# A change to a kernel

A Trainium2 kernel in raw Bass. Each change is traced through the code before it is run; then its result is given, and at the end why.

## The inputs

From the reference program:

~~~python
kernel_name = 'mk_conv_seq_d2_conv_nchw256_7ca1c2'
~~~

The reference program's inputs, by name, type and shape:

~~~text
x: float32 [4, 256, 64, 64]
L0_conv_w1: float32 [16, 256]
L0_conv_b1: float32 [16]
L1_conv_weights: float32 [256, 256, 3, 3]
L1_conv_gamma: float32 [256]
L1_conv_beta: float32 [256]
~~~

## The kernel

This version passes the check below. Parts that the changes do not touch are left out, as marked.

~~~python
from contextlib import ExitStack
import numpy as np
import concourse.bass as bass
from concourse import mybir
F32 = mybir.dt.float32
F32R = mybir.dt.float32r
BF16 = mybir.dt.bfloat16
I16 = mybir.dt.int16
ALU = mybir.AluOpType
ACT = mybir.ActivationFunctionType
AX = mybir.AxisListType
ds = bass.ds
NB, C, H, W = 4, 256, 64, 64
N = H * W
CT = C // 128
KF = 16
KE = 3 * KF
KS = KE + 2
S0 = 64
MT = N // 128
QC = 512
QT = QC // 128
CH = N // QC
NT = NB * CH
GM = 2
G = MT // GM
NG = NT * G
GW = GM * QC
SU = 2 * G
LAG = 24
RP = 3
SL = N // 512
FW = 512
FU = N // (2 * FW)
XP = 6
XB = 3
XG = MT // 4
DEN = 10.0
EPS = 1e-5
TAPS = 9
PW = W + 2
UR = 16
UN = H // UR
UP = UR // 2
VK = 4
VLEN = VK * CT * UP * PW
PADLEN = CT * (UR + 2) * PW
YX = VLEN - 3 * UR * W
def v_view(t):
    return t[:, 0:VLEN].rearrange("p (k c r w) -> p k c r w", k=VK, c=CT, w=PW)
def pad_view(t):
    return t[:, 0:PADLEN // 2].bitcast(BF16).rearrange("p (c r w) -> p c r w", c=CT, w=PW)
def load_x2(sp, x2d, b, to, sems):
    view = x2d.rearrange("(b t p n) -> b t p n", t=CT, p=128, n=N)
    per = UR * W
    for k in range(UN):
        for c in range(CT):
            sp.dma_start(to[:, c, k * per:(k + 1) * per], view[b, c, :, k * per:(k + 1) * per]
                         ).then_inc(sems[k], 16)
def sign_unit(nc, act, b, u, r, r_in, due, pads, signed, tiles=range(CT)):
    lo, hi = max(u * UR - 1, 0), min((u + 1) * UR + 1, H)
    for k in range(lo // UR, (hi - 1) // UR + 1):
        act.wait_ge(r_in[k], due)
    row = lo - (u * UR - 1)
    for c in tiles:
        nc.scalar.activation(pads[u % 2][:, c, row:row + hi - lo, 1:1 + W],
                             r[:, c, lo * W:hi * W].rearrange("p (h w) -> p h w", w=W),
                             ACT.Sign).then_inc(signed, 1)
def transform_unit(nc, pad, v, v_done):
    d = [pad[:, :, k:k + 2 * UP - 1:2, :] for k in range(4)]
    nc.gpsimd.tensor_tensor(v[:, 0], d[0], d[2], ALU.subtract)
    nc.gpsimd.tensor_tensor(v[:, 1], d[1], d[2], ALU.add)
    nc.gpsimd.tensor_tensor(v[:, 2], d[2], d[1], ALU.subtract)
    nc.gpsimd.tensor_tensor(v[:, 3], d[1], d[3], ALU.subtract).then_inc(v_done, 1)
def attention(nc, x, xt, w1r, cols, wn, wt, rd, x2d, T0, shared):
    xn, An, Bn, fw, tab, wk, al, sems = shared
    w_in, w_signed, wk_done, al_done, r0_in, pad_zero, signed, v_done, x2_stored = sems
    pads = [pad_view(fw), pad_view(tab)]
    V = [v_view(An), v_view(Bn)]
    sw = [xn[:, c, TAPS * C:TAPS * C * 3 // 2].bitcast(BF16).rearrange("p (t o) -> p t o", o=C) for c in range(CT)]
    with ExitStack() as ctx:
        def sb(name, shape, dt):
            return ctx.enter_context(nc.sbuf_tensor(name, shape, dt))
        def ps(name, shape, dt=F32):
            return ctx.enter_context(nc.psum_tensor(name, shape, dt))
        def sem(name):
            return ctx.enter_context(nc.semaphore(name))
        T = [T0, sb("T1", [128, N], F32R)]
        U = [sb(f"U{k}", [128, QC], F32R) for k in range(2)]
        xh = sb("xh", [128, MT, C], F32R)
        xl = sb("xl", [128, MT, C], F32R)
        P = sb("P", [128, 2, GW], F32)
        Ph = sb("Ph", [128, RP, GW], F32R)
        Pl = sb("Pl", [128, RP, GW], F32R)
        xres = sb("xres", [128, 2, CT, QC], F32)
        tc = sb("tc", [128, CT, QC], F32)
        R = sb("R", [128, QC], F32)
        tb = sb("tb", [128, CT, QC], F32)
        sr = sb("sr", [128, 32], F32)
        sh = sb("sh", [128, QT], F32R)
        rows_t = sb("rows_t", [128, 32], F32)
        nb = sb("nb", [128, 2, SU], F32)
        bsum = sb("bsum", [128, 2, SU], F32)
        dd = sb("dd", [128, SU], F32)
        wg = sb("wg", [128, SU], F32)
        wd = sb("wd", [128, SU], F32)
        negm = sb("negm", [128, QT], F32)
        den = sb("den", [128, QT], F32)
        col = sb("col", [128, 2], F32)
        Fp = [xn[:, 1, k * FW:(k + 1) * FW] for k in range(2)]
        f1 = [xn[:, 1, (2 + k) * FW:(3 + k) * FW] for k in range(2)]
        hl = [xn[:, 1, (4 + k) * FW:(5 + k) * FW] for k in range(2)]
        w1s = xn[:, 1, 6 * FW:6 * FW + CT * 64].rearrange("p (c k) -> p c k", c=CT)
        xp = [t[:, k * 2048:(k + 1) * 2048].bitcast(F32).rearrange("p (c n) -> p c n", c=CT)
              for t in (An, Bn) for k in range(2)]
        xp += [t[:, 0:1024].rearrange("p (c n) -> p c n", c=CT) for t in (fw, tab)]
        landed = [wk[:, :, :, :, :].rearrange("p c k x o -> p (c k x o)")[
            :, m * 8 * C:(m + 1) * 8 * C].bitcast(F32).rearrange("p (k c) -> p k c", k=4) for m in range(XB)]
        acc_t = [ps(f"acct_{c}", [128, QC]) for c in range(CT)]
        accb = ps("accb", [128, CT * QC])
        acc_b = [accb[:, c * QC:(c + 1) * QC] for c in range(CT)]
        ee = ps("ee", [128, GW])
        scw = ps("scw", [128, GW])
        sc = [scw[:, k * 512:(k + 1) * 512] for k in range(2)]
        wide = [scw, ee, accb]
        w1_in = sem("w1_in")
        col_in = sem("col_in")
        fill_done = sem("fill_done")
        xp_in = [sem(f"xp_in{k}") for k in range(XP)]
        f_filled = sem("f_filled")
        fp_done = sem("fp_done")
        f1_done = sem("f1_done")
        hl_done = sem("hl_done")
        ts_in = [sem(f"ts_in{k}") for k in range(2)]
        te_in = [sem(f"te_in{k}") for k in range(2)]
        us_in = [sem(f"us_in{k}") for k in range(2)]
        ue_in = [sem(f"ue_in{k}") for k in range(2)]
        row_in = sem("row_in")
        s_done = sem("s_done")
        nmax_done = sem("nmax_done")
        bsum_done = sem("bsum_done")
        negm_done = sem("negm_done")
        dd_done = sem("dd_done")
        wg_done = sem("wg_done")
        wd_done = sem("wd_done")
        den_done = sem("den_done")
        shift_h = sem("shift_h")
# ... lines 148 to 155 left out
        e_done = sem("e_done")
        p_done = sem("p_done")
        ph_done = sem("ph_done")
        pl_done = sem("pl_done")
# ... lines 160 to 166 left out
        outer_done = sem("outer_done")
        inner_done = sem("inner_done")
        PA = G * (NT - 1)
        UH = LAG - 2
        def unit_count(v):
            return v + 1 - UH if v >= 2 * UH else v // 2 + 1
        def unit_at(v):
            t, w = divmod(v, SU)
            pair, half = divmod(w, 2)
            j, i = divmod(pair, QT)
            return t, 2 * j + half, i
        HEAD_F = {0: (0, 1, 2), 4: (3,)}
        HEAD_HL = {0: (0, 1), 2: (2,), 4: (3,)}
        steps = [divmod(n, G) for n in range(-LAG, NG)]
        xb = x.rearrange("(b t p n) -> b p t n", t=CT, p=128, n=N)
        def projected(t, g):
            b, q = divmod(t, CH)
            if t >= 0 and b < NB - 1 and 1 <= q <= FU and g == 5:
                return (b + 1) * FU + q - 1
            return None
        def part_groups(t):
            if t == NT - 1:
                return (1, 2, 3, 4, 5, 6)
            if t % CH == 0:
                return (2, 5, 8, 11, 12, 13)
            if t % CH == CH - 1:
                return (1, 2, 3, 6, 9, 12)
            return (1, 3, 5, 7, 12, 13)
        def split_at(t, g):
            b, q = divmod(t, CH)
            if t < 0 or q not in (0, CH - 1):
                return None
            n = g + (G if q == 0 else 0) - 3
            nxt = b if q == 0 else b + 1
            if n % 3 == 2 or not 0 <= n // 3 < XG or not 0 < nxt < NB:
                return None
            return 2 * (nxt * XG + n // 3) + n % 3
        block = ctx.enter_context(nc.Block())
        @block.sync
        def _(sp):
            def load_piece(s):
                if s >= XP:
                    sp.wait_ge(f_filled, 2 * ((s - XP) // 2 + 1))
                b, sl = divmod(s, SL)
                sp.dma_start(xp[s % XP], xb[b, :, :, sl * 512:(sl + 1) * 512]).then_inc(xp_in[s % XP], 16)
            def load_xt(m):
                if m >= XB:
                    sp.wait_ge(xl_done, 2 * (m - XB + 1))
                at = m * (4 * 128 * C)
                sp.dma_start(landed[m % XB].rearrange("p k c -> p (k c)"),
                             xt[at:at + 4 * 128 * C].rearrange("(p n) -> p n", p=128)).then_inc(xt_in[m % XB], 16)
            def load_res(t):
                b, q = divmod(t, CH)
                if t >= 2:
                    sp.wait_ge(x2_stored, 16 * (t - 1))
                sp.dma_start(xres[:, t % 2], xb[b, :, :, q * QC:(q + 1) * QC]).then_inc(xres_in[t % 2], 16)
            def f_rows(s):
                b, k = divmod(s, FU)
                if b >= 2:
                    sp.wait_ge(e_done, (b - 1) * CH * G)
                sp.wait_ge(hl_done, s + 1)
                for base, landed_in in ((S0, ts_in), (0, te_in)):
                    for j in range(2):
                        at = (2 * k + j) * 512
                        sp.dma_start(T[b % 2][base:base + KS, at:at + 512].bitcast(F32),
                                     hl[s % 2][j * S0:j * S0 + KS, :]).then_inc(landed_in[s % 2], 16)
            def scan_rows(t):
# ... lines 234 to 239 left out
                if t >= 2:
                    sp.wait_ge(s_done, unit_count(SU * (t - 1) - 1))
                    sp.wait_ge(ue_in[t % 2], 16 * (t // 2))
                if t < 2:
                    src, row, s = hl[0], t * S0, slice(0, QC)
                else:
                    src, row, s = T[b % 2].bitcast(F32), S0, slice(q * QC, (q + 1) * QC)
                for to, at in ((0, 0), (1, 2), (2, 1)):
                    sp.dma_start(U[t % 2][S0 + to * KF:S0 + (to + 1) * KF, :].bitcast(F32),
                                 src[row + at * KF:row + (at + 1) * KF, s]).then_inc(us_in[t % 2], 16)
            def energy_rows(t):
                sp.wait_ge(us_in[t % 2], 48 * (t // 2 + 1))
                if t >= 2:
                    sp.wait_ge(e_done, G * (t - 1))
                sp.dma_start(U[t % 2][0:KE, :].bitcast(F32), U[t % 2][S0:S0 + KE, :].bitcast(F32)).then_inc(ue_in[t % 2], 16)
            def shift_rows(t):
                sp.wait_ge(row_done, t + 1)
                for j in range(4):
                    sp.dma_start(U[t % 2][KE:KS, :].bitcast(F32).rearrange("k (i c) -> k i c", i=QT)[
                        :, :, j * 32:(j + 1) * 32], rows_t[j * 32:j * 32 + 2 * QT, :]).then_inc(row_in, 16)
                if t >= 1:
                    sp.wait_ge(r_in, 16 * t)
                for j in range(4):
                    sp.dma_start(rd.rearrange("(i c) -> i c", i=QT)[:, j * 32:(j + 1) * 32],
                                 rows_t[j * 32 + 2 * QT:j * 32 + 3 * QT, :]).then_inc(rd_out, 16)
            def load_r(t):
                sp.wait_ge(rd_out, 64 * (t + 1))
                if t >= 1:
                    sp.wait_ge(top_done, CT * t)
                    sp.wait_ge(scaled, CT * t)
                sp.dma_start(R[:], rd.rearrange("(o n) -> o n", o=1).to_broadcast([128, QC])).then_inc(r_in, 16)
            def store_x2(t):
                b, q = divmod(t, CH)
                sp.wait_ge(x2_done, CT * (t + 1))
                sp.dma_start(x2d.rearrange("(b t p n) -> b p t n", t=CT, p=128, n=N)[b, :, :, q * QC:(q + 1) * QC],
                             xres[:, t % 2]).then_inc(x2_stored, 16)
            sp.dma_start(w1s, w1r.rearrange("(t p) k -> p t k", p=128)).then_inc(w1_in, 16)
            load_piece(0)
# ... lines 278 to 289 left out
            load_res(0)
            for t in range(-1, NT):
                b, q = divmod(t, CH)
                for g in range(G):
                    if g == 1 and 0 <= t + 1 < NT:
                        energy_rows(t + 1)
                    if t == -1 and g in (2, 4, 6, 8, 10):
# ... lines 297 to 320 left out
                    if t == NT - 3 and g == 13:
                        for c in range(CT):
                            sp.dma_start(xn[:, c, 0:TAPS * C], wt[c]).then_inc(w_in, 16)
                    if t == NT - 2 and g == 12:
                        sp.wait_ge(w_signed, CT)
                        for c in range(CT):
                            sp.dma_start(xn[:, c, 0:TAPS * C], wn[c]).then_inc(w_in, 16)
                    if t == NT - 1 and g == 2:
                        sp.wait_ge(al_done, CT)
                        sp.wait_ge(wk_done, 1)
                        sp.wait_ge(row_in, 64 * NT)
                        load_x2(sp, x2d, 0, xn, r0_in)
            store_x2(NT - 2)
            store_x2(NT - 1)
        @block.tensor
        def _(pe):
            held = [None]
            def project(s, bank):
                for k in range(2 * s, 2 * s + 2):
                    pe.wait_ge(xp_in[k % XP], 16 * (k // XP + 1))
                for c in range(CT):
                    for j in range(2):
                        mm = pe.matmul(bank[j * S0:(j + 1) * S0, 0:512], w1s[:, c, :], xp[(2 * s + j) % XP][:, c, :],
                                       start=c == 0, stop=c == CT - 1)
                        if c == CT - 1:
                            mm.then_inc(f_filled, 1)
            def energy(e, k):
                t, g = divmod(e, G)
                b = t // CH
                m = g * GM + k
                return pe.matmul(ee[:, k * QC:(k + 1) * QC], T[b % 2][0:KS, m * 128:(m + 1) * 128],
                                 U[t % 2][0:KS, :], start=True, stop=True)
            def scan(v):
                t, j, i = unit_at(v)
                if v // 2 >= UH + 1:
                    pe.wait_ge(bsum_done, unit_count(v - 2))
                elif v % 2 == 0:
                    pe.wait_ge(bsum_done, (UH - 1) // 3 * 3 + 1)
                pe.matmul(sc[v % 2], U[t % 2][S0:S0 + KE, i * 128:(i + 1) * 128],
                          T[t // CH % 2][S0:S0 + KE, j * 512:(j + 1) * 512], start=True, stop=True).then_inc(s_done, 1)
            def scan_wide(u):
                t, j, i = unit_at(2 * u)
                if u >= 3:
                    pe.wait_ge(bsum_done, u - 2)
                for k in range(2):
                    mm = pe.matmul(wide[u % 3][:, k * 512:(k + 1) * 512],
                                   U[t % 2][S0:S0 + KE, i * 128:(i + 1) * 128],
                                   T[t // CH % 2][S0:S0 + KE, (j + k) * 512:(j + k + 1) * 512], start=True, stop=True)
                mm.then_inc(s_done, 1)
            def attend(t, g, c, i, half):
                k, w, p = ((0, xh, Ph), (0, xl, Ph), (1, xh, Ph), (1, xl, Ph), (0, xh, Pl), (1, xh, Pl))[i]
                s = (t * G + g) % RP
                rows = slice(half * 64, (half + 1) * 64)
                to = (acc_t, acc_b)[half][c]
                return pe.matmul(to[:, :], w[rows, g * GM + k, c * 128:(c + 1) * 128], p[rows, s, k * QC:(k + 1) * QC],
                                 start=g == 0 and i == 0, stop=g == G - 1 and i == 5)
            pe.wait_ge(w1_in, 16)
            for t, g in steps:
# ... lines 379 to 381 left out
                for s in HEAD_F.get(u, ()):
                    if s >= 2:
                        pe.wait_ge(fp_done, s - 1)
                    project(s, acc_t[s % 2])
                if 0 <= e < NG:
                    if e > 0:
                        pe.wait_ge(p_done, e)
                    else:
                        pe.wait_ge(bsum_done, (UH - 2) // 3 * 3 + 2)
                    if e % (G * CH) == 0:
                        for k in range(2):
# ... lines 393 to 396 left out
                    if e % G == 0:
                        pe.wait_ge(ue_in[e // G % 2], 16 * (e // G // 2 + 1))
                        pe.wait_ge(row_in, 64 * (e // G + 1))
                if u < NG:
                    if u % G == 0:
                        pe.wait_ge(us_in[u // G % 2], 48 * (u // G // 2 + 1))
                    if u < G and u % 4 == 0:
                        pe.wait_ge(ts_in[u // 4 % 2], 32 * (u // 8 + 1))
                    elif u % (G * CH) == 0:
                        for k in range(2):
                            pe.wait_ge(ts_in[k], 32 * (u // (G * CH) + 1) * FU // 2)
                if 0 <= e < NG:
                    energy(e, 0)
                if u < UH:
                    scan_wide(u)
                elif u < NG:
                    scan(2 * u)
                if 0 <= e < NG:
                    energy(e, 1).then_inc(e_done, 1)
                if n >= 0:
                    if n < PA:
                        pe.wait_ge(ph_done, n + 1)
                    else:
                        pe.wait_ge(p_done, n + 1)
                    pe.wait_ge(xl_done, 2 * b * XG + g + 1)
                for c in range(CT):
                    if n >= 0:
                        if g == 0 and t > 0:
                            pe.wait_ge(top_done, CT * (t - 1) + c + 1)
                            pe.wait_ge(bot_done, CT * (t - 1) + c + 1)
                        if n == 0 and c == 0:
                            pe.wait_ge(fp_done, FU)
                            pe.wait_ge(bsum_done, (UH - 3) // 3 * 3 + 3)
                        for i in range(6):
                            if c == 0 and i == 4:
                                pe.wait_ge(pl_done, n + 1)
                            bot = attend(t, g, c, i, 1)
                            top = attend(t, g, c, i, 0)
                            if i == 5 and c == 0 and g == G - 1:
                                bot.then_inc(acc_done, 1)
                                top.then_inc(acc_done, 1)
                            if i == 5 and c == CT - 1:
                                bot.then_inc(av_done, 1)
                                top.then_inc(av_done, 1)
                    if c == 0 and UH <= u < NG:
                        scan(2 * u + 1)
                    if c == 0 and projected(t, g) is not None:
                        pe.wait_ge(p_done, e + 1)
                        project(projected(t, g), ee)
                        held[0] = (fp_done, projected(t, g) + 1)
        @block.scalar
        def _(act):
            def exps(e):
                act.wait_ge(e_done, e + 1)
                if e >= 2:
                    act.wait_ge(pl_done, e - 1)
                mm = nc.scalar.activation(P[:, e % 2, :], ee[:], ACT.Exp)
                if e < PA:
                    mm.then_inc(p_done, 1)
                else:
                    act.wait_ge(av_done, 2 * (e - RP + 1))
                    nc.scalar.activation(Ph[:, e % RP, :], ee[:], ACT.Exp).then_inc(p_done, 1)
            def block_sum(v, to):
                t, j, i = unit_at(v)
                w = j * QT + i
                act.wait_ge(nmax_done, unit_count(v))
                nc.scalar.activation(to, to, ACT.Exp, bias=nb[:, t % 2, w:w + 1],
                                     accum_out=bsum[:, t % 2, w:w + 1]).then_inc(bsum_done, 1)
            def copy_bottom(t, c):
                if c == 0:
                    act.wait_ge(acc_done, 2 * (t + 1))
                else:
                    act.wait_ge(av_done, 2 * G * (t + 1))
                if t > 0:
                    act.wait_ge(x2_done, CT * (t - 1) + c + 1)
                nc.scalar.copy(tb[:, c, :], acc_b[c][:]).then_inc(bot_done, 1)
            def copy_f(s, bank):
                act.wait_ge(f_filled, 2 * (s + 1))
                if s >= 2:
                    act.wait_ge(hl_done, s - 1)
                nc.scalar.activation(Fp[s % 2][0:S0 + KS, :], bank[0:S0 + KS, 0:512], ACT.Identity,
                                     bias=col[0:S0 + KS, 0:1]).then_inc(fp_done, 1)
# ... lines 479 to 481 left out
            for t, g in steps:
# ... lines 483 to 486 left out
                if g == 0 and t >= 1:
                    copy_bottom(t - 1, 1)
                if 0 <= e < NG:
                    exps(e)
                if u < UH:
                    block_sum(2 * u, wide[u % 3][:])
                elif u < NG:
                    block_sum(2 * u, sc[0])
                if g == G - 1 and 0 <= t < NT - 1:
                    copy_bottom(t, 0)
                if UH <= u < NG:
                    block_sum(2 * u + 1, sc[1])
                if g == 8 and 0 <= t + 1 < NT:
                    act.wait_ge(dd_done, t + 2)
                    nc.scalar.activation(wg[:], dd[:], ACT.Exp).then_inc(wg_done, 1)
                if projected(t, g) is not None:
                    copy_f(projected(t, g), ee)
                h = split_at(t, g)
                if h is not None:
# ... lines 506 to 509 left out
                    nc.scalar.copy(xh[:, 2 * k:2 * k + 2, :], landed[m % XB][:, 2 * p:2 * p + 2, :]).then_inc(xh_done, 1)
                if t == NT - 2 and g in (8, 10):
                    c = g // 2 - 4
                    act.wait_ge(w_in, 16 * CT)
                    nc.scalar.activation(sw[c].rearrange("p t o -> p (t o)"), xn[:, c, 0:TAPS * C],
                                         ACT.Sign).then_inc(w_signed, 1)
                if t == NT - 1 and 7 <= g < 11:
                    k, c = divmod(g - 7, CT)
                    act.wait_ge(pad_zero, 2)
                    sign_unit(nc, act, 0, k, xn, r0_in, 32, pads, signed, (c,))
        @block.vector
        def _(dve):
# ... lines 522 to 534 left out
            def block_max(v, of):
                t, j, i = unit_at(v)
                w = j * QT + i
                dve.wait_ge(s_done, unit_count(v))
                nc.vector.tensor_reduce(nb[:, t % 2, w:w + 1], of, AX.X, ALU.max,
                                        negate=True).then_inc(nmax_done, 1)
            def lower(e):
                if e < PA:
                    dve.wait_ge(ph_done, e + 1)
                else:
                    dve.wait_ge(p_done, e + 1)
                if e >= RP:
                    dve.wait_ge(av_done, 2 * (e - RP + 1))
                nc.vector.tensor_tensor(Pl[:, e % RP, :], P[:, e % 2, :], Ph[:, e % RP, :].bitcast(F32),
                                        ALU.subtract).then_inc(pl_done, 1)
            def scale_top(t, c):
                dve.wait_ge(r_in, 16 * (t + 1))
                if c == 0:
                    dve.wait_ge(acc_done, 2 * (t + 1))
                else:
                    dve.wait_ge(av_done, 2 * G * (t + 1))
                if t > 0:
                    dve.wait_ge(joined, CT * (t - 1) + c + 1)
                nc.vector.tensor_tensor(tc[:, c, :], acc_t[c][:], R[:], ALU.mult).then_inc(top_done, 1)
            def finish(c):
                t = NT - 1
                d = CT * t + c
                scale_top(t, c)
# ... lines 563 to 571 left out
            def row_max(t):
                dve.wait_ge(nmax_done, unit_count(SU * (t + 1) - 1))
                if t > 0:
                    dve.wait_ge(stat_done, t)
                nc.vector.tensor_reduce(negm[:], nb[:, t % 2, :].rearrange("p (j i) -> p i j", i=QT), AX.X,
                                        ALU.min).then_inc(negm_done, 1)
                dve.wait_ge(negm_done, t + 1)
                nc.vector.tensor_copy(sh[:], negm[:]).then_inc(shift_h, 1)
                nc.vector.tensor_tensor(dd[:].rearrange("p (j i) -> p j i", i=QT),
                                        negm[:].rearrange("p (o i) -> p o i", o=1).to_broadcast([128, SL, QT]),
                                        nb[:, t % 2, :].rearrange("p (j i) -> p j i", i=QT),
                                        ALU.subtract).then_inc(dd_done, 1)
            def row_weights(t):
                dve.wait_ge(wg_done, t + 1)
                dve.wait_ge(bsum_done, unit_count(SU * (t + 1) - 1))
                nc.vector.scalar_tensor_tensor(wd[:], wg[:], DEN, bsum[:, t % 2, :], ALU.mult, ALU.mult
                                               ).then_inc(wd_done, 1)
                if t > 0:
                    dve.wait_ge(row_done, t)
                dve.wait_ge(shift_h, t + 1)
                nc.vector.tensor_copy(sr[:, 0:QT], sh[:].bitcast(F32))
                nc.vector.tensor_tensor(sr[:, QT:2 * QT], negm[:], sh[:].bitcast(F32), ALU.subtract)
            def row_sum(t):
                dve.wait_ge(wd_done, t + 1)
                nc.vector.tensor_reduce(den[:], wd[:].rearrange("p (j i) -> p i j", i=QT), AX.X,
                                        ALU.add).then_inc(den_done, 1)
                dve.wait_ge(den_done, t + 1)
                nc.vector.reciprocal(sr[:, 2 * QT:3 * QT], den[:]).then_inc(stat_done, 1)
                dve.wait_ge(stat_done, t + 1)
                if t > 0:
                    dve.wait_ge(row_in, 64 * t)
                    dve.wait_ge(rd_out, 64 * t)
                nc.vector.transpose(rows_t[:], sr[:]).then_inc(row_done, 1)
            def make_weights(c, part):
                rows = [sw[c][:, 3 * k:3 * k + 3, :] for k in range(3)]
                if part == 0:
                    dve.wait_ge(w_signed, c + 1)
                    dve.wait_ge(xl_done, 2 * NB * XG)
                    nc.vector.tensor_copy(wk[:, c, 0, :, :], rows[0])
                    nc.vector.tensor_copy(wk[:, c, 3, :, :], rows[2])
                    nc.vector.tensor_tensor(wk[:, c, 1, :, :], rows[0], rows[2], ALU.add).then_inc(outer_done, 1)
                if part == 1:
                    dve.wait_ge(outer_done, c + 1)
                    nc.vector.tensor_tensor(wk[:, c, 2, :, :], wk[:, c, 1, :, :], rows[1],
                                            ALU.subtract).then_inc(inner_done, 1)
                if part == 2:
                    dve.wait_ge(inner_done, c + 1)
                    last = nc.vector.tensor_tensor(wk[:, c, 1, :, :], wk[:, c, 1, :, :], rows[1], ALU.add)
                    if c == CT - 1:
                        last.then_inc(wk_done, 1)
            dve.wait_ge(col_in, 16)
            dve.wait_ge(fill_done, 3)
            for t, g in steps:
# ... lines 625 to 630 left out
                if u < UH:
                    block_max(2 * u, wide[u % 3][:])
                elif u < NG:
                    block_max(2 * u, sc[0])
                if 0 <= e - 1 < NG:
                    lower(e - 1)
                if g == G - 1 and 0 <= t < NT - 1:
                    scale_top(t, 0)
                if g == G - 1 and t == NT - 1:
                    finish(0)
                if UH <= u < NG:
                    block_max(2 * u + 1, sc[1])
                if g == 7 and 0 <= t + 1 < NT:
                    row_max(t + 1)
                if g == 9 and 0 <= t + 1 < NT:
                    row_weights(t + 1)
                if g == 10 and 0 <= t + 1 < NT:
                    row_sum(t + 1)
                if projected(t, g) is not None:
                    split_f(projected(t, g))
                if t == NT - 2 and 9 <= g < 9 + 3 * CT:
                    make_weights(*divmod(g - 9, 3))
                if t == NT - 1 and g in (0, 1):
                    dve.wait_ge(w_in, 16 * 2 * CT)
                    c = g
                    nc.vector.tensor_reduce(al[:, c:c + 1], xn[:, c, 0:TAPS * C], AX.X, ALU.add,
                                            apply_absolute_value=True).then_inc(al_done, 1)
            finish(1)
        @block.gpsimd
        def _(pool):
            nc.gpsimd.memset(sr[:], 0.0).then_inc(fill_done, 1)
            nc.gpsimd.memset(nb[:], 1e30).then_inc(fill_done, 1)
            nc.gpsimd.memset(bsum[:], 0.0).then_inc(fill_done, 1)
            def lower_x(h):
                m, p = divmod(h, 2)
                k = h % (2 * XG)
                tiles = slice(2 * k, 2 * k + 2)
                if m < XG:
                    pool.wait_ge(xt_in[m % XB], 16 * (m // XB + 1))
                    nc.gpsimd.tensor_copy(xh[:, tiles, :], landed[m % XB][:, 2 * p:2 * p + 2, :]).then_inc(xh_done, 1)
                pool.wait_ge(xh_done, h + 1)
                nc.gpsimd.tensor_tensor(xl[:, tiles, :], landed[m % XB][:, 2 * p:2 * p + 2, :],
                                        xh[:, tiles, :].bitcast(F32), ALU.subtract).then_inc(xl_done, 1)
            def round_p(e):
                pool.wait_ge(p_done, e + 1)
                if e >= RP:
                    pool.wait_ge(av_done, 2 * (e - RP + 1))
                nc.gpsimd.tensor_copy(Ph[:, e % RP, :], P[:, e % 2, :]).then_inc(ph_done, 1)
            def scale_bottom(t, c):
                pool.wait_ge(r_in, 16 * (t + 1))
                pool.wait_ge(bot_done, CT * t + c + 1)
                nc.gpsimd.tensor_tensor(tb[:, c, :], tb[:, c, :], R[:], ALU.mult).then_inc(scaled, 1)
            def join(t, c):
                pool.wait_ge(scaled, CT * t + c + 1)
                pool.wait_ge(top_done, CT * t + c + 1)
                nc.gpsimd.tensor_tensor(tb[:, c, :], tb[:, c, :], tc[:, c, :], ALU.add).then_inc(joined, 1)
            def add_x(t, c):
                pool.wait_ge(joined, CT * t + c + 1)
                pool.wait_ge(xres_in[t % 2], 16 * (t // 2 + 1))
                nc.gpsimd.tensor_tensor(xres[:, t % 2, c, :], tb[:, c, :], xres[:, t % 2, c, :],
                                        ALU.add).then_inc(x2_done, 1)
            for h in range(2 * XG):
                lower_x(h)
            for t, g in steps:
                n = t * G + g
                e = n + 2
                if 0 <= e < PA:
                    round_p(e)
                part = None
                if t >= 1 and g in part_groups(t):
                    part = part_groups(t).index(g)
                if part in (0, 1):
                    scale_bottom(t - 1, part)
                if part in (2, 4):
                    join(t - 1, part // 4)
                if part in (3, 5):
                    add_x(t - 1, part // 5)
                h = split_at(*divmod(n - 1, G))
                if h is not None:
                    lower_x(h)
                if t == NT - 2 and g == 4:
                    pool.wait_ge(f_filled, 2 * NB * FU)
                    for k in range(2):
                        nc.gpsimd.memset((fw, tab)[k][:], 0.0).then_inc(pad_zero, 1)
                if t == NT - 1 and g in (9, 12):
                    k = g // 3 - 3
                    pool.wait_ge(signed, CT * (k + 1))
                    transform_unit(nc, pads[k], V[k], v_done)
def convolution(nc, gb, x2d, out, shared):
    SLOT = (0, 1, 2, 0)
    PIECE = UR * W
    NU = NB * UN
    xn, An, Bn, fw, tab, wk, al, sems = shared
    w_in, w_signed, wk_done, al_done, r0_in, pad_zero, signed, v_done, x2_stored = sems
    pads = [pad_view(fw), pad_view(tab)]
    wk_flat = wk[:, :, :, :, :].rearrange("p c k x o -> p (c k x o)")
    spare = [fw[:, 0:PIECE], tab[:, 0:PIECE]]
    homes = [t[:, m * 2 * PIECE:(m + 1) * 2 * PIECE].bitcast(F32) for t in (Bn, An, wk_flat) for m in range(2)] + spare
    with ExitStack() as ctx:
        def sb(name, shape, dt):
            return ctx.enter_context(nc.sbuf_tensor(name, shape, dt))
        def sem(name):
            return ctx.enter_context(nc.semaphore(name))
        xr = [xn, sb("xr1", [128, CT, N], F32), sb("xr2", [128, CT, N], F32)]
        Yv = sb("Yv", [128, CT * NB * N + YX], I16)
        Y = [Yv[:, o * NB * N:(o + 1) * NB * N] for o in range(CT)]
        late = CT * NB * N - 3 * PIECE
        V = [v_view(An), v_view(Bn), v_view(Yv[:, late:late + VLEN].bitcast(BF16))]
        m1 = sb("m1", [128, CT, UP * W], I16)
        plus = sb("plus", [128, UP * W], I16)
        minus = sb("minus", [128, UP * W], I16)
        none = sb("none", [128, CT, 1, PW], BF16)
        g2 = sb("g2", [128, 4], F32)
        st = sb("st", [128, CT, NU * 2, 6], F32)
        mv = sb("mv", [128, CT, 2], F32)
        sm = sb("sm", [128, 12, CT], F32)
        eps = sb("eps", [128, 1], F32)
        pm = [[ctx.enter_context(nc.psum_tensor(f"pm{o}_{k}", [128, UP * W], F32)) for k in range(VK)]
              for o in range(CT)]
        g_in = sem("g_in")
        r_in = [r0_in] + [[sem(f"r_in{slot}_{k}") for k in range(UN)] for slot in (1, 2)]
        m_filled = sem("conv_filled")
        m1_done = sem("m1_done")
        half_done = sem("half_done")
        y_done = sem("y_done")
        edge_done = sem("edge_done")
        none_done = sem("none_done")
        stats_done = sem("stats_done")
        eps_done = sem("eps_done")
        step = sem("step")
        aggregated = sem("aggregated")
        root_in = sem("root_in")
        root_done = sem("root_done")
        coef_done = sem("coef_done")
        home_in = [sem(f"home_in{h}") for h in range(2 * UN)]
        shift_added = sem("shift_added")
        r_dve = sem("r_dve")
        r_pool = sem("r_pool")
        stored = sem("stored")
        block = ctx.enter_context(nc.Block())
        SM = (lambda k, c: sm[:, k, c:c + 1])
        places = [(U, o) for U in range(NU - 3) for o in range(CT)]
        places += [(NU - 3, 0), (NU - 2, 0), (NU - 1, 0), (NU - 2, 1), (NU - 3, 1), (NU - 1, 1)]
        NP = len(places)
        LAST0 = NP - 4
        ORDER = (1, 2, 0, 3)
# ... lines 777 to 783 left out
        EARLY = 7
        POOLED = (0, 2, 3, 5, 6)
        @block.sync
        def _(sp):
            sp.dma_start(g2[:], gb).then_inc(g_in, 16)
            load_x2(sp, x2d, 1, xr[1], r_in[1])
            load_x2(sp, x2d, 2, xr[2], r_in[2])
            sp.wait_ge(signed, CT * UN)
            sp.wait_ge(x2_stored, 16 * NT)
            load_x2(sp, x2d, 3, xr[0], r_in[0])
            view = x2d.rearrange("(b t p n) -> b t p n", t=CT, p=128, n=N)
            def load_home(h):
                c, k = divmod(h, UN)
                sp.dma_start(homes[h], view[0, c, :, k * PIECE:(k + 1) * PIECE]).then_inc(home_in[h], 16)
            for n, (b, c, k, r) in enumerate(pieces):
                if n == 4:
                    sp.wait_ge(m_filled, (NP - 1) * VK)
                    load_home(0)
                    load_home(1)
                if n == 7:
                    sp.wait_ge(m_filled, NP * VK)
                    sp.wait_ge(r_pool, len(POOLED))
                    for h in range(2, 2 * UN):
                        load_home(h)
                if n in POOLED:
                    sp.wait_ge(r_pool, POOLED.index(n) + 1)
                else:
                    sp.wait_ge(r_dve, n + 1 - sum(m < n for m in POOLED))
                sp.dma_start(out[b, c * 128:(c + 1) * 128, k * PIECE:(k + 1) * PIECE], r).then_inc(stored, 16)
            sp.wait_ge(stored, 16 * len(pieces))
        @block.gpsimd
        def _(pool):
            nc.gpsimd.memset(none[:], 0.0).then_inc(none_done, 1)
            pool.wait_ge(none_done, 1)
            edges = 0
            for U in range(2, NU):
                u = U % UN
                if U == 2:
                    pool.wait_ge(x2_stored, 16 * NT)
                if U >= 3:
                    pool.wait_ge(m_filled, (U - 2) * (VK * CT))
                if u in (0, UN - 1):
                    pool.wait_ge(v_done, U - 1)
                if u == 0:
                    nc.gpsimd.tensor_tensor(pads[0][:, :, 0:1, :], none[:], none[:], ALU.add).then_inc(edge_done, 1)
                    edges += 1
                    pool.wait_ge(edge_done, edges)
                if u == UN - 1:
                    nc.gpsimd.tensor_tensor(pads[1][:, :, UR + 1:UR + 2, :], none[:], none[:],
                                            ALU.add).then_inc(edge_done, 1)
                    edges += 1
                    pool.wait_ge(edge_done, edges)
                pool.wait_ge(signed, U * CT + CT)
                transform_unit(nc, pads[u % 2], V[U % 3], v_done)
            for j, n in enumerate(POOLED):
                b, c, k, r = pieces[n]
                pool.wait_ge(shift_added, n + 1)
                pool.wait_ge(r_in[SLOT[b]][k], 64 if b == 3 else 32)
                nc.gpsimd.tensor_tensor(r, spare[j % 2], r, ALU.add).then_inc(r_pool, 1)
        @block.scalar
        def _(act):
            def copy_m(i):
                act.wait_ge(m_filled, VK * i + 1)
                if i >= 2:
                    act.wait_ge(half_done, 2 * (i - 1))
                nc.scalar.copy(m1[:, i % 2, :], pm[i % 2][1][:]).then_inc(m1_done, 1)
            def root(c):
                act.wait_ge(root_in, c + 1)
                nc.scalar.activation(SM(3, c), SM(2, c), ACT.Sqrt, bias=eps[:]).then_inc(root_done, 1)
            def add_shift(n):
                b, c, k, r = pieces[n]
                act.wait_ge(coef_done, c + 1)
                if n in POOLED:
                    j = POOLED.index(n)
                    act.wait_ge(v_done, NU)
                    if j >= 2:
                        act.wait_ge(r_pool, j - 1)
                    nc.scalar.activation(spare[j % 2], Y[c][:, b * N + k * PIECE:b * N + (k + 1) * PIECE], ACT.Identity,
                                         bias=SM(9, c), scale=SM(7, c)).then_inc(shift_added, 1)
                    return
                if b:
                    act.wait_ge(r_in[SLOT[b]][k], 64 if b == 3 else 32)
                else:
                    act.wait_ge(home_in[c * UN + k], 16)
                nc.scalar.activation(r, r, ACT.Identity, bias=SM(9, c)).then_inc(shift_added, 1)
            for i, (U, o) in enumerate(places):
                S = i // CT + 2
                if i % CT == 0 and S < NU:
                    b, u = divmod(S, UN)
                    act.wait_ge(v_done, S - 1)
                    sign_unit(nc, act, b, u, xr[SLOT[b]], r_in[SLOT[b]], 64 if b == 3 else 32, pads, signed)
                copy_m(i)
                if i == LAST0 + 1:
                    root(0)
                    for n in range(3):
                        add_shift(n)
                if i == LAST0 + 2:
                    for n in range(3, 6):
                        add_shift(n)
                if i == LAST0 + 3:
                    for n in range(6, 9):
                        add_shift(n)
            root(1)
            for n in range(9, len(pieces)):
                add_shift(n)
        @block.tensor
        def _(pe):
            pe.wait_ge(wk_done, 1)
            for i, (U, o) in enumerate(places):
                pe.wait_ge(v_done, U + 1)
                if i >= 2:
                    pe.wait_ge(y_done, i - 1)
                for k in ORDER:
                    for c in range(CT):
                        for dx in range(3):
                            mm = pe.matmul(pm[i % 2][k][:], wk[:, c, k, dx, o * 128:(o + 1) * 128],
                                           V[U % 3][:, k, c, :, dx:dx + W],
                                           start=c == 0 and dx == 0, stop=c == CT - 1 and dx == 2)
                    mm.then_inc(m_filled, 1)
        @block.vector
        def _(dve):
            nc.vector.memset(eps[:], EPS).then_inc(eps_done, 1)
            dve.wait_ge(al_done, CT)
            dve.wait_ge(g_in, 16)
            dve.wait_ge(eps_done, 1)
            count = [0]
            def then(ins):
                count[0] += 1
                ins.then_inc(step, 1)
                dve.wait_ge(step, count[0])
            then(nc.vector.tensor_scalar(sm[:, 0, :], al[:], 1.0 / (C * TAPS), None, ALU.mult))
            then(nc.vector.tensor_tensor(sm[:, 1, :], sm[:, 0, :], sm[:, 0, :], ALU.mult))
            then(nc.vector.tensor_tensor(sm[:, 5, :], sm[:, 0, :], g2[:, 0:2], ALU.mult))
            def output(i):
                U, o = places[i]
                p = pm[i % 2]
                rows = Y[o][:, U * PIECE:(U + 1) * PIECE].rearrange("p (r two w) -> p r two w", two=2, w=W)
                dve.wait_ge(m1_done, i + 1)
                dve.wait_ge(m_filled, i * VK + 2)
                nc.vector.tensor_tensor(plus[:], p[2][:], m1[:, i % 2, :], ALU.add).then_inc(half_done, 1)
                nc.vector.tensor_tensor(minus[:], m1[:, i % 2, :], p[2][:], ALU.subtract).then_inc(half_done, 1)
                dve.wait_ge(half_done, 2 * i + 2)
                dve.wait_ge(m_filled, i * VK + 3)
                nc.vector.scalar_tensor_tensor(
                    rows[:, :, 0, :], plus[:].rearrange("p (r w) -> p r w", w=W), 0.5,
                    p[0][:].rearrange("p (r w) -> p r w", w=W), ALU.mult, ALU.add)
                dve.wait_ge(m_filled, i * VK + 4)
                nc.vector.scalar_tensor_tensor(
                    rows[:, :, 1, :], minus[:].rearrange("p (r w) -> p r w", w=W), 0.5,
                    p[3][:].rearrange("p (r w) -> p r w", w=W), ALU.mult, ALU.subtract).then_inc(y_done, 1)
                dve.wait_ge(y_done, i + 1)
                for k in range(2):
                    at = U * PIECE + k * 512
                    nc.vector.bn_stats(st[:, o, U * 2 + k, :], Y[o][:, at:at + 512]).then_inc(stats_done, 1)
            def coefficients(c, seen):
                dve.wait_ge(stats_done, seen)
                nc.vector.bn_aggr(mv[:, c, :], st[:, c, :, :].rearrange("p a s -> p (a s)")).then_inc(aggregated, 1)
                dve.wait_ge(aggregated, c + 1)
                nc.vector.tensor_tensor(SM(2, c), SM(1, c), mv[:, c, 1:2], ALU.mult).then_inc(root_in, 1)
                dve.wait_ge(root_done, c + 1)
                then(nc.vector.reciprocal(SM(4, c), SM(3, c)))
                then(nc.vector.tensor_tensor(SM(7, c), SM(5, c), SM(4, c), ALU.mult))
                then(nc.vector.tensor_tensor(SM(8, c), SM(7, c), mv[:, c, 0:1], ALU.mult))
                nc.vector.tensor_tensor(SM(9, c), g2[:, 2 + c:3 + c], SM(8, c), ALU.subtract).then_inc(coef_done, 1)
            def scale_add(n):
                b, c, k, r = pieces[n]
                dve.wait_ge(shift_added, n + 1)
                nc.vector.scalar_tensor_tensor(r, Y[c][:, b * N + k * PIECE:b * N + (k + 1) * PIECE],
                                               SM(7, c), r, ALU.mult, ALU.add).then_inc(r_dve, 1)
            for i in range(NP):
                output(i)
                if i == LAST0:
                    coefficients(0, 2 * (LAST0 + 1))
                if i == LAST0 + 1:
                    scale_add(1)
                if i == LAST0 + 2:
                    scale_add(4)
            coefficients(1, 2 * NP)
            for n in range(EARLY, len(pieces)):
                scale_add(n)
def build(nc, x, xt, w1r, cols, wn, wt, gb, rd, x2d, out):
    with ExitStack() as ctx:
        def sb(name, shape, dt):
            return ctx.enter_context(nc.sbuf_tensor(name, shape, dt))
        def sem(name):
            return ctx.enter_context(nc.semaphore(name))
        with nc.sbuf_tensor("T0", [128, N], F32R) as T0:
            pass
        xn = sb("xn", [128, CT, N], F32)
        An = sb("An", [128, VLEN], BF16)
        Bn = sb("Bn", [128, VLEN], BF16)
        fw = sb("fw", [128, PADLEN // 2], F32)
        tab = sb("tab", [128, PADLEN // 2], F32)
        wk = sb("wk", [128, CT, VK, 3, C], BF16)
        al = sb("al", [128, CT], F32)
        sems = (sem("w_in"), sem("w_signed"), sem("wk_done"), sem("al_done"),
                [sem(f"r_in0_{k}") for k in range(UN)], sem("pad_zero"), sem("signed"), sem("v_done"),
                sem("x2_stored"))
        shared = (xn, An, Bn, fw, tab, wk, al, sems)
        attention(nc, x, xt, w1r, cols, wn, wt, rd, x2d, T0, shared)
        convolution(nc, gb, x2d, out, shared)
def kernel(x, L0_conv_w1, L0_conv_b1, L1_conv_weights, L1_conv_gamma, L1_conv_beta):
    import concourse.bacc as bacc
    from concourse.bass_utils import run_bass_kernel_spmd as run
    f32 = np.float32
    w1, b1, w = (np.asarray(a) for a in (L0_conv_w1, L0_conv_b1, L1_conv_weights))
    w1r = np.zeros((C, 64), f32)
    cols = np.zeros((128, 2), f32)
    for r, low in enumerate((0, 1, 0)):
        w1r[:, r * KF:(r + 1) * KF] = w1.T
        for base in (0, S0):
            rows = slice(base + r * KF, base + (r + 1) * KF)
            cols[rows, 0] = b1
            cols[rows, 1] = -1.0 if low else 0.0
            cols[base + KE:base + KS, 0] = 1.0
    gb = np.concatenate([np.asarray(a).reshape(CT, 128).T for a in (L1_conv_gamma, L1_conv_beta)], axis=1)
    arrays = {
        "x": np.ascontiguousarray(np.asarray(x).reshape(-1)),
        "xt": np.ascontiguousarray(np.asarray(x).reshape(NB, C, XG, 4, 128).transpose(0, 2, 4, 3, 1).reshape(-1)),
        "w1r": w1r, "cols": cols,
        "wn": np.ascontiguousarray(w.reshape(CT, 128, C * TAPS)),
        "wt": np.ascontiguousarray(w.reshape(C, CT, 128, TAPS).transpose(1, 2, 3, 0).reshape(CT, 128, TAPS * C)),
        "gb": np.ascontiguousarray(gb),
    }
    nc = bacc.Bacc("TRN2", target_bir_lowering=False, num_devices=1)
    args = [nc.dram_tensor(n, a.shape, F32, kind="ExternalInput").ap() for n, a in arrays.items()]
    args.append(nc.dram_tensor("rd", (QC,), F32, kind="Internal").ap())
    args.append(nc.dram_tensor("x2", (NB * C * N,), F32, kind="Internal").ap())
    args.append(nc.dram_tensor("out", (NB, C, N), F32, kind="ExternalOutput").ap())
    build(nc, *args)
    return run(nc, [arrays], core_ids=[0]).results[0]["out"].reshape(NB, C, H, W)
~~~

## The check

Each version is built for the chip and then run in the instruction-level simulator with its race detector on. The run must end, and the outputs must be finite and agree with the reference within bounds. A version can fail by a data race, a semaphore race, a deadlock, NaN or inf, wrong values, a read of memory that it has not written, or a refusal by the build. The simulator fills memory that was never written with NaN and refuses most reads of bytes that still belong to an earlier tile.

## Change 1, to the kernel above

~~~diff
--- before.py
+++ after.py
@@ -74,7 +74,7 @@
     nc.gpsimd.tensor_tensor(v[:, 3], d[1], d[3], ALU.subtract).then_inc(v_done, 1)
 def attention(nc, x, xt, w1r, cols, wn, wt, rd, x2d, T0, shared):
     xn, An, Bn, fw, tab, wk, al, sems = shared
-    w_in, w_signed, wk_done, al_done, r0_in, pad_zero, signed, v_done, x2_stored = sems
+    w_in, w_signed, wk_done, al_done, r0_in, pad_zero, signed, v_done, x2_stored, m_filled = sems
     pads = [pad_view(fw), pad_view(tab)]
     V = [v_view(An), v_view(Bn)]
     sw = [xn[:, c, TAPS * C:TAPS * C * 3 // 2].bitcast(BF16).rearrange("p (t o) -> p t o", o=C) for c in range(CT)]
@@ -188,10 +188,10 @@
             if t == NT - 1:
                 return (1, 2, 3, 4, 5, 6)
             if t % CH == 0:
-                return (2, 5, 8, 11, 12, 13)
+                return (2, 5, 6, 11, 12, 13)
             if t % CH == CH - 1:
-                return (1, 2, 3, 6, 9, 12)
-            return (1, 3, 5, 7, 12, 13)
+                return (1, 2, 4, 5, 11, 12)
+            return (1, 3, 5, 11, 12, 13)
         def split_at(t, g):
             b, q = divmod(t, CH)
             if t < 0 or q not in (0, CH - 1):
@@ -444,6 +444,17 @@
                         pe.wait_ge(p_done, e + 1)
                         project(projected(t, g), ee)
                         held[0] = (fp_done, projected(t, g) + 1)
+            pe.wait_ge(p_done, NG)
+            pe.wait_ge(bsum_done, unit_count(SU * NT - 1))
+            pe.wait_ge(wk_done, 1)
+            pe.wait_ge(v_done, 1)
+            first = [t[:, k * QC:(k + 1) * QC] for t in (ee, scw) for k in range(2)]
+            for k in (1, 2, 0, 3):
+                for c in range(CT):
+                    for dx in range(3):
+                        mm = pe.matmul(first[k], wk[:, c, k, dx, 0:128], V[0][:, k, c, :, dx:dx + W],
+                                       start=c == 0 and dx == 0, stop=c == CT - 1 and dx == 2)
+                mm.then_inc(m_filled, 1)
         @block.scalar
         def _(act):
             def exps(e):
@@ -721,7 +732,7 @@
     PIECE = UR * W
     NU = NB * UN
     xn, An, Bn, fw, tab, wk, al, sems = shared
-    w_in, w_signed, wk_done, al_done, r0_in, pad_zero, signed, v_done, x2_stored = sems
+    w_in, w_signed, wk_done, al_done, r0_in, pad_zero, signed, v_done, x2_stored, m_filled = sems
     pads = [pad_view(fw), pad_view(tab)]
     wk_flat = wk[:, :, :, :, :].rearrange("p c k x o -> p (c k x o)")
     spare = [fw[:, 0:PIECE], tab[:, 0:PIECE]]
@@ -746,10 +757,9 @@
         sm = sb("sm", [128, 12, CT], F32)
         eps = sb("eps", [128, 1], F32)
         pm = [[ctx.enter_context(nc.psum_tensor(f"pm{o}_{k}", [128, UP * W], F32)) for k in range(VK)]
-              for o in range(CT)]
+              for o in (1, 0)][::-1]
         g_in = sem("g_in")
         r_in = [r0_in] + [[sem(f"r_in{slot}_{k}") for k in range(UN)] for slot in (1, 2)]
-        m_filled = sem("conv_filled")
         m1_done = sem("m1_done")
         half_done = sem("half_done")
         y_done = sem("y_done")
@@ -888,8 +898,9 @@
                 add_shift(n)
         @block.tensor
         def _(pe):
-            pe.wait_ge(wk_done, 1)
             for i, (U, o) in enumerate(places):
+                if i == 0:
+                    continue
                 pe.wait_ge(v_done, U + 1)
                 if i >= 2:
                     pe.wait_ge(y_done, i - 1)
@@ -978,7 +989,7 @@
         al = sb("al", [128, CT], F32)
         sems = (sem("w_in"), sem("w_signed"), sem("wk_done"), sem("al_done"),
                 [sem(f"r_in0_{k}") for k in range(UN)], sem("pad_zero"), sem("signed"), sem("v_done"),
-                sem("x2_stored"))
+                sem("x2_stored"), sem("conv_filled"))
         shared = (xn, An, Bn, fw, tab, wk, al, sems)
         attention(nc, x, xt, w1r, cols, wn, wt, rd, x2d, T0, shared)
         convolution(nc, gb, x2d, out, shared)
~~~

### Trace

1. Hunks in diff order.
- `attention` unpacks a tenth semaphore, `m_filled`.
- `part_groups`: three tuples move Pool steps of `join` and `add_x` (buffers `tb`, `tc`, `xres`).
- Attention's tensor block gains four waits and 24 matmuls after its loop, into `ee` and `scw`, reading `wk` and `V[0]` (`An`), with four increments of `m_filled`.
- `convolution` unpacks `m_filled` too.
- `pm` is allocated for `o in (1, 0)` and reversed; the local `m_filled` goes.
- Convolution's tensor block loses `wait_ge(wk_done, 1)` and skips i = 0.
- `build` creates `sem("conv_filled")` in the outer scope.

2. Unpacking. `sems` has w_in, w_signed, wk_done, al_done, the r_in0 list, pad_zero, signed, v_done, x2_stored, conv_filled: ten entries. Both unpack lines have ten names, in that order. The counter lives in `build`'s ExitStack, so it survives the end of `attention`. One more semaphore is live during attention; the printed ones are well below 256.

3. Part order. Does each tuple still list six increasing groups below G = 16? (2,5,6,11,12,13), (1,2,4,5,11,12) and (1,3,5,11,12,13) do. Parts 0,1 are `scale_bottom`, 2 and 4 are `join`, 3 and 5 are `add_x`. Parts 0 and 1 keep their groups in the first (2,5) and last (1,2) classes, and in the middle class (1,3). Thus `scaled`, which `load_r` waits for, keeps its place.

4. Could the moved parts deadlock? Take middle tile t = 10. `join(9, 0)` stays at g = 5 and needs `top_done` 19, from `scale_top(9, 0)` at DVE step (9,15). `add_x(9, 0)` goes from g = 7 to g = 11. Its reader is `copy_bottom(10, 0)` on ACT at (10,15), waiting `x2_done` 19. Pool at (10,11) needs `joined` 19 and `xres_in[1]`, neither depending on ACT at (10,15). `round_p` at that step concerns e = n+2, issued before the part. Between g = 7 and g = 11 nothing printed waits on the first half of `x2_done`.
Tile t = 8 (first class): `join(7, 0)` goes from g = 8 to 6; top_done 15 came from step (7,15), and bottom c = 0 was scaled at g = 2. `scale_bottom(7, 1)` at g = 5 needs `bot_done` 16 from ACT at (8,0). Tile t = 15 (last class): `join(14, 0)` at 4, `add_x(14, 0)` at 5, `join(14, 1)` at 11 instead of 9, `add_x(14, 1)` at 12 as before. `scale_top(15, 1)` waits `joined` 30; its call sits in the omitted vector lines, but it must follow the finished sums of tile 15, since it waits `av_done` 2*16*16 = 512, which is reached only at g = 15. Pool at g = 11 precedes that.
The final `x2_done` of a tile stays at groups 13, 12, 13, so the sync queue's `store_x2` (its call is in omitted lines) sees its full count at the old step. t = NT-1 returns the first, untouched tuple.

5. Overwrites under the new part order. Is `tb` or `tc` rewritten too early? `copy_bottom(t, c)` waits `x2_done` CT*(t-1)+c+1, and `scale_top` waits `joined` CT*(t-1)+c+1. These are counts of the consumer, not of time, so the new placement cannot open a race.

6. PSUM placement. Attention order: acct_0 (bank 0), acct_1 (1), accb (2,3), ee (4,5), scw (6,7), eight banks in all, taking ascending allocation as the names come. `first` = ee[0:512], ee[512:1024], scw[0:512], scw[512:1024] = banks 4,5,6,7. The comprehension now allocates pm1_0..3 in banks 0..3, then pm0_0..3 in 4..7; `[::-1]` makes `pm[0]` the pm0 list. So pm[0][k] is bank 4+k and equals `first[k]`. Bytes are therefore written under `ee`/`scw` and read under `pm0_k`. Was the memory written before the read? Each of the four groups covers 128 partitions x 512 columns, the whole bank. The ascending order is an allocator property not printed; it is the residual risk of this change.

7. Who still touches banks 4..7 when the new matmuls start? `ee` is read by `exps` on ACT: P first, then for e >= PA a second activation to Ph carrying `p_done`. One increment per e, so NG = 512 means every read has completed; ACT is strict FIFO and the increment is on its last read. `copy_f` on `ee` ended in batch 2: `projected` needs b < NB-1, and ACT runs it before later `exps`. `scw` is read by DVE `block_max`, then rewritten in place by ACT `block_sum`, which waits `nmax_done`. v = SU*NT-1 = 1023 gives unit_count = 1023+1-22 = 1002. Increments: 22 wide units plus 1024-44 = 980, total 1002. Reachable and final. PE's own last `energy` and `scan` writes precede in program order; matmuls complete in order.

8. Does the remaining tail work collide by bank? `finish(0)` and `finish(1)` call `scale_top`, reading acct banks 0,1; the bottoms are in 2,3. The rest of `finish` is omitted. The printed readers of `ee` and `scw` are exhausted in step 7, so tail readers and new writes are in different banks.

9. Operands. `wk_done` 1 comes from the last instruction of `make_weights(1, 2)`, DVE at (30,14); it is last in its queue order of six parts. `wk[:, c, k, dx, 0:128]` equals the old slice for o = 0. `V[0]` is `v_view(An)`, the same view as the convolution's V[0]. `v_done` 1 is on the fourth Pool instruction of unit 0 at (31,9). The eight cores each run their own instructions in sequence, so the last one's completion on all cores covers the first three. An's early use as `xp` ended with the projections. Both operands are bf16, and the output is 128 x 512 fp32 in one bank.

10. Can PE wait for ever at `v_done`? Pool (31,9) needs `signed` 2; ACT at (31,7) and (31,8) needs `pad_zero` 2 and `r0_in` 32; sync at (31,2) needs al_done, wk_done and `row_in` 64*32. None needs a post-loop matmul. Of them PE's loop waits only on `row_in`, whose count needs no post-loop matmul either, so all `av_done` and `acc_done` counts arrive before this wait. No cycle.

11. Flags and counts. `start` at c = 0, dx = 0 clears only its own bank; k runs 1,2,0,3 as ORDER does. Four increments give m_filled = 4. Convolution i = 1 brings 8, the last i brings NP*4. ACT `copy_m(0)` waits 1 and reads bank 5 (k = 1). DVE waits 2, 3, 4 for k = 2, 0, 3. All thresholds keep their meaning.

12. Convolution's first written banks. i = 1 now writes pm[1], banks 0..3, order 1,2,0,3, having no `y_done` wait. Does `finish(1)`, reading acct_1 = bank 1, race it? Before, i = 0 wrote exactly those banks in exactly that order as PE's first work in this block, after `wk_done` and `v_done` 1, both of which PE has now also passed. Banks, order and the block boundary are identical, so the ordering facts are those of the version that passed the detector, and PE arrives no earlier relative to its waits. i = 2 rewrites banks 4..7 after `y_done` 1. `wk_done` is still covered by the earlier wait on the same queue.

13. Reuse of An: Pool at U = 3 waits `m_filled` (3-2)*8 = 8, which requires i = 0 and i = 1, both readers of V[0]. The early increments cannot satisfy it alone, since they reach only 4.

14. Weighing. No printed wait is unreachable, no count drifts, and each moved access has its wait. The riskiest new access is the matmul group into `ee`/`scw` while ACT and DVE drain; `pe.wait_ge(p_done, NG)` and `pe.wait_ge(bsum_done, unit_count(SU * NT - 1))` close it. The read through `pm0_k` rests on the swapped allocation of step 6. The forecast is a pass.

Verdict before the run: it passes the check (chance of passing: 88 in 100).

### Result

The version read memory that it had not written, or went out of bounds.

~~~text
RuntimeError: Attempt to read data for psum tensor pm0_1 (id: 11) accessed memory that's potentially conflicting with
  - ee (line 85, 
~~~

## Trying a fix

The message refuses a read through `pm0_1` (id 11), because its bytes conflict with `ee`; "line 85" belongs to `ee`, and the text is cut there. With pm1_0 to pm1_3 allocated first, pm0_1 is bank 5, the second half of `ee`. For i = 0 the added `pe.matmul(first[k], ...)` writes that bank through `ee`, and `if i == 0: continue` removes the write through `pm0_1`. After `m_filled` reaches 1, `copy_m(0)` reads `pm[0][1]`, whose bytes still belong to `ee`. Step 6 placed the banks correctly but took equal addresses for equal tensors. The DVE reads of pm0_2, pm0_0 and pm0_3 have the same slip over `scw` and `ee`. Writer and reader need one live tensor. Keeping `ee` and `scw` open in `build` and using their halves as `pm[0]` mends all four banks and keeps the early matmuls.

~~~diff
--- before.py
+++ after.py
@@ -74,5 +74,5 @@
     nc.gpsimd.tensor_tensor(v[:, 3], d[1], d[3], ALU.subtract).then_inc(v_done, 1)
 def attention(nc, x, xt, w1r, cols, wn, wt, rd, x2d, T0, shared):
-    xn, An, Bn, fw, tab, wk, al, sems = shared
+    xn, An, Bn, fw, tab, wk, al, sems, ee, scw = shared
     w_in, w_signed, wk_done, al_done, r0_in, pad_zero, signed, v_done, x2_stored, m_filled = sems
     pads = [pad_view(fw), pad_view(tab)]
@@ -120,6 +120,4 @@
         accb = ps("accb", [128, CT * QC])
         acc_b = [accb[:, c * QC:(c + 1) * QC] for c in range(CT)]
-        ee = ps("ee", [128, GW])
-        scw = ps("scw", [128, GW])
         sc = [scw[:, k * 512:(k + 1) * 512] for k in range(2)]
         wide = [scw, ee, accb]
@@ -732,5 +730,5 @@
     PIECE = UR * W
     NU = NB * UN
-    xn, An, Bn, fw, tab, wk, al, sems = shared
+    xn, An, Bn, fw, tab, wk, al, sems, ee, scw = shared
     w_in, w_signed, wk_done, al_done, r0_in, pad_zero, signed, v_done, x2_stored, m_filled = sems
     pads = [pad_view(fw), pad_view(tab)]
@@ -757,6 +755,6 @@
         sm = sb("sm", [128, 12, CT], F32)
         eps = sb("eps", [128, 1], F32)
-        pm = [[ctx.enter_context(nc.psum_tensor(f"pm{o}_{k}", [128, UP * W], F32)) for k in range(VK)]
-              for o in (1, 0)][::-1]
+        pm = [[t[:, k * QC:(k + 1) * QC] for t in (ee, scw) for k in range(2)],
+              [ctx.enter_context(nc.psum_tensor(f"pm1_{k}", [128, UP * W], F32)) for k in range(VK)]]
         g_in = sem("g_in")
         r_in = [r0_in] + [[sem(f"r_in{slot}_{k}") for k in range(UN)] for slot in (1, 2)]
@@ -991,5 +989,7 @@
                 [sem(f"r_in0_{k}") for k in range(UN)], sem("pad_zero"), sem("signed"), sem("v_done"),
                 sem("x2_stored"), sem("conv_filled"))
-        shared = (xn, An, Bn, fw, tab, wk, al, sems)
+        ee = ctx.enter_context(nc.psum_tensor("ee", [128, GW], F32))
+        scw = ctx.enter_context(nc.psum_tensor("scw", [128, GW], F32))
+        shared = (xn, An, Bn, fw, tab, wk, al, sems, ee, scw)
         attention(nc, x, xt, w1r, cols, wn, wt, rd, x2d, T0, shared)
         convolution(nc, gb, x2d, out, shared)
~~~

All reads and writes of `pm[0]` now use `ee` and `scw`, so no early result changes owner. Each half has QC = 512 = UP * W columns, one bank. The two tensors take four banks for both phases; attention's accumulators, then `pm1_k`, take the other four, making eight. No semaphore count changes. The remaining risks are a hidden ordering fault around the early matmuls and a left-out line that clashes with the shared names; both look small. Chance of passing: 88 in 100.

The patched version passed the check.

The run confirms that `pm[0]` may be read through the tensors that the early matmuls write; the patched version was not run on a chip. The patch keeps those matmuls and adds no wait. It holds `ee` and `scw` through both phases. If the banks fall as step 6 says, the failed version already computed the same sums, so the patch then only quiets the check: the matmuls, reads and waits stay the same, and only the tensor names and possibly the bank numbers differ. What it adds is that writer and reader share their bytes by construction and no longer by allocation order. The try's "`pm0_1` is bank 5" assumes ascending allocation, which is not printed; the message shows only an overlap with `ee`. Its "Writer and reader need one live tensor" asks too much: the scope of `T0` closes at once in `build`, with `pass`, and `attention` still writes and reads `T0` in versions that pass. What counts is that the bytes read were last written through the reader's own tensor. The five hunks were tested together.

## Why change 1 failed

The check's rule decides: the simulator "refuses most reads of bytes that still belong to an earlier tile", and by the message this read is one of them. Before the change, convolution's own i = 0 matmuls wrote each `pm0_k` under its own name before ACT or DVE read it.

The Trainium skill's page on PSUM ties stored data to no tensor name. If each `pm0_k` lies on the bank that step 6 gives it, a chip would likely read the right sums (not run).

The trace in hindsight. Step 6 went wrong. It set down the deciding fact, "Bytes are therefore written under `ee`/`scw` and read under `pm0_k`", and then asked only whether the full bank was covered. It left only the allocation order as a risk, and step 14 repeated that.

The check's own wording refuses most such reads, and the printed code showed the rest: `ps` enters each tensor into `attention`'s stack, while `convolution` makes new ones. Step 11 followed the read of `copy_m(0)` to bank 5 and checked its semaphore threshold, but not its owner. Step 9 compared the views of `V[0]`, whose `An` does live in `build`, and did not put the same question to the output. The patched version gives the output such a home.

The counts recomputed from steps 4, 7 and 11 hold: 19 for `x2_done`, 1002 for `bsum_done`, 4 for `m_filled`.

To carry over. When a change writes a result in one allocation scope and reads it in the next, check that the reader uses the tensor through which the bytes were last written; equal banks and a satisfied semaphore do not pass this checker.
